# A change to a kernel

A Trainium2 kernel in raw Bass. Each change is traced through the code before it is run; then its result is given, and at the end why.

## The inputs

From the reference program:

~~~python
kernel_name = 'mk_prb_d1_jaxref_r8_18aa20'
~~~

The reference program's inputs, by name, type and shape:

~~~text
L0_attn_x: float32 [2, 1024, 256]
L0_attn_wq_down: float32 [256, 192]
L0_attn_wq_nope: float32 [192, 2048]
L0_attn_wq_rope: float32 [192, 1024]
L0_attn_wkv_down: float32 [256, 64]
L0_attn_wv_up: float32 [64, 3072]
L0_attn_wk_nope: float32 [64, 2048]
L0_attn_wk_rope: float32 [64, 1024]
L0_attn_wo: float32 [3072, 256]
L0_ffn_gate_w: float32 [32, 256]
L0_ffn_w_gate_proj: float32 [32, 96, 256]
L0_ffn_w_up_proj: float32 [32, 96, 256]
L0_ffn_w_down_proj: float32 [32, 256, 96]
~~~

## The kernel

This version passes the check below. Parts that the changes do not touch are left out, as marked.

~~~python
import numpy as np
import concourse.bass as bass
import concourse.mybir as mybir
from contextlib import ExitStack
F32 = mybir.dt.float32
F32R = mybir.dt.float32r
BF16 = mybir.dt.bfloat16
ALU = mybir.AluOpType
ACT = mybir.ActivationFunctionType
AXX, AXXY = mybir.AxisListType.X, mybir.AxisListType.XY
B, T, C = 2, 1024, 256
N = B * T
H, DN, DR = 16, 128, 64
D = DN + DR
QR, KVR = 192, 64
E, I, TOPK = 32, 96, 8
P = 128
NT = N // P
CH = 512
NCH = N // CH
TPC = CH // P
PAIRS = H // 2
SCALE = 1.0 / D ** 0.5
EPS = 1e-5
MASKED = -float(2 ** 120)
IT = E * I // P
PAIRSWAP = [x ^ 1 for x in range(32)]
def ge(engine, semaphore, value):
    if not isinstance(value, int) or value > 0:
        engine.wait_ge(semaphore, value)
def tensors(nc, ctx, specs):
    return [ctx.enter_context(nc.sbuf_tensor(name, shape, dt)) for name, shape, dt in specs]
def fold_nope(nc, raw_a, out):
    qn = raw_a[:, 0:512].rearrange("p (e n) -> p e n", e=2)
    kn = raw_a[:, 512:640].rearrange("p (e n) -> p e n", e=2)
    for part in range(2):
        for at, e in ((0, 1), (64, 0)):
            mm = nc.tensor.matmul(out[:, part * P + at:part * P + at + 64], qn[:, e, part * P:(part + 1) * P],
                                  kn[:, e, :], start=True, stop=True)
    return mm
def prepare(nc, d, keep):
    ctx = ExitStack()
    with ctx:
# ... lines 44 to 50 left out
        ps_t = [[ctx.enter_context(nc.psum_tensor(f"ps_t{h}{k}", [P, CH], F32)) for k in range(2)] for h in range(2)]
        ps_l = [ctx.enter_context(nc.psum_tensor(f"ps_l{k}", [P, CH], F32)) for k in range(3)]
        ps_n = ctx.enter_context(nc.psum_tensor("ps_n", [P, CH], F32))
        sem = lambda name: ctx.enter_context(nc.semaphore(name))
# ... lines 55 to 81 left out
        def _(dve):
            def normalise(g):
# ... lines 84 to 91 left out
                dve.wait_ge(aggregated, TPC * (g + 1))
                nc.vector.tensor_scalar(var[:, q], mv[:, q, 1], EPS, None, ALU.add).then_inc(norm_step, 1)
                dve.wait_ge(std_done, g + 1)
                nc.vector.reciprocal(rinv[:, q], std[:, q]).then_inc(norm_step, 1)
# ... lines 96 to 104 left out
                for t in tiles:
                    nc.vector.tensor_scalar(xn[:, t, :], x[:, t, :], mv[:, t, 0:1], rinv[:, t:t + 1],
                                            ALU.subtract, ALU.mult).then_inc(normed, 1)
            def low_parts(g):
                s = slice(g * CH, (g + 1) * CH)
                b, c = g // 2, g % 2
                cs = slice(c * CH, (c + 1) * CH)
                for count, lo, ps, hi in (
# ... lines 113 to 118 left out
                    if count == 3:
                        nc.vector.scalar_tensor_tensor(lo, ps, SCALE, hi.bitcast(F32), ALU.mult, ALU.subtract).then_inc(lo_done, 1)
                    else:
                        nc.vector.tensor_tensor(lo, ps, hi.bitcast(F32), ALU.subtract).then_inc(lo_done, 1)
            def split_first_weights():
                dve.wait_ge(ahead_loaded, 16 * 5)
                raw = keep["raw_a"][:, 640:1024]
                nc.vector.tensor_copy(keep["rhi"][:, :], raw).then_inc(keep["a_split"], 1)
                dve.wait_ge(folded, 1)
                nc.vector.tensor_copy(keep["lhi"][:, :], ps_t[0][0][:, 0:256]).then_inc(keep["a_split"], 1)
                dve.wait_ge(keep["a_split"], 2)
                nc.vector.tensor_tensor(keep["rlo"][:, :], raw, keep["rhi"][:, :].bitcast(F32), ALU.subtract).then_inc(keep["a_split"], 1)
                nc.vector.tensor_tensor(keep["llo"][:, :], ps_t[0][0][:, 0:256], keep["lhi"][:, :].bitcast(F32), ALU.subtract).then_inc(keep["a_split"], 1)
            for g in range(NCH):
                normalise(g)
# ... lines 134 to 138 left out
        def _(pool):
            nc.gpsimd.memset(keep["yacc"][:, :, :], 0.0).then_inc(y_zeroed, 1)
            pool.wait_ge(y_zeroed, 1)
# ... lines 142 to 144 left out
            def root(g):
                act.wait_ge(norm_step, 6 * g + 1)
                nc.scalar.activation(std[:, g * TPC:(g + 1) * TPC], var[:, g * TPC:(g + 1) * TPC], ACT.Sqrt).then_inc(std_done, 1)
            def take_xT(g):
                act.wait_ge(transposed, 2 * TPC * (g + 1))
                for k in range(2):
                    nc.scalar.activation(xT[:, k, g * CH:(g + 1) * CH], ps_t[g % 2][k][:, :], ACT.Copy).then_inc(xT_ready, 1)
# ... lines 152 to 183 left out
            def turn(g):
                ge(pe, xT_ready, 2 * (g - 1))
                for j in range(TPC):
                    t = g * TPC + j
                    pe.wait_ge(normed, t + 1)
                    for k in range(2):
                        nc.tensor.transpose(ps_t[g % 2][k][:, j * P:(j + 1) * P], xn[:, t, k * P:(k + 1) * P], ident[:, :]).then_inc(transposed, 1)
# ... lines 191 to 215 left out
ROUND = 1024
UNITS = ROUND // CH
SLOTS = 3
UP_AT, DOWN_AT, TW = C, 2 * C, 3 * C
TURN_EXPERTS = SLOTS * P // I
assert TURN_EXPERTS * I == SLOTS * P and IT % SLOTS == 0
def load_routing(sp, d, to, slot, turn, loaded):
    for expert in range(slot * P // I, (slot * P + P - 1) // I + 1):
        first, end = max(0, expert * I - slot * P), min(P, (expert + 1) * I - slot * P)
        source = d["wT"][bass.ds(turn * TURN_EXPERTS + expert, 1), :].broadcast_to([end - first, ROUND])
        sp.dma_start(to[first:end, :], source).then_inc(loaded, 16)
ROUTED = 16 * 2
TILES = T // P
PROLOGUE = ["QR0", "KR0", "QL0", "QR1", "KR1", "QL1"]
STAGE = ["QR0", "Lp", "KR0", "QL0", "QR1", "KR1", "Yp0", "Yp1", "L0", "B", "QL1", "WA", "Y0", "Y1"]
TURNS = {"QR0": "W0", "KR0": "W1", "QL0": "W2", "QR1": "W3"}
SPARE = {"Lp": 0, "QR1": 0, "W3": 0, "KR0": 1, "KR1": 1, "W1": 1}
def misc_order(first=False, last=False):
    got = []
    for b in range(B):
        for name in STAGE:
            if (name in ("B", "WA") and b) or (first and b == 0 and name in ("Lp", "Yp0", "Yp1")):
                continue
            if last and b and name in TURNS:
                got.append((b, TURNS[name]))
                continue
            if last and (name == "WA" or (b and name in PROLOGUE)):
                continue
            got.append((b, name))
    return got
FIRST, LATER, LAST = misc_order(first=True), misc_order(), misc_order(last=True)
AFTER_FIRST = len(PROLOGUE) + len(FIRST)
BEFORE_LAST = AFTER_FIRST + len(LATER) * (PAIRS - 2)
def misc(i, b, name):
    if b is None:
        return PROLOGUE.index(name)
    if isinstance(i, int) and i == 0:
        return len(PROLOGUE) + FIRST.index((b, name))
    if isinstance(i, int) and i == PAIRS - 1:
        return BEFORE_LAST + LAST.index((b, name))
    pos = LATER.index((b, name))
    if isinstance(i, int):
        return AFTER_FIRST + len(LATER) * (i - 1) + pos
    return i * len(LATER) + (AFTER_FIRST - len(LATER) + pos)
def misc_predecessor(i, b, name):
    spare = SPARE.get(name)
    order = FIRST if isinstance(i, int) and i == 0 else LAST if isinstance(i, int) and i == PAIRS - 1 else LATER
    if spare is not None:
        earlier = [x for x in order[:order.index((b, name))] if x[0] == b and SPARE.get(x[1]) == spare]
        return (i, *earlier[-1]) if earlier else None
    earlier = [x for x in order[:order.index((b, name))] if x[1] not in SPARE]
    if earlier:
        return (i, *earlier[-1])
    return (0, None, PROLOGUE[-1]) if isinstance(i, int) and i == 0 else (i - 1, *LATER[-1])
def halves_of(t):
    if t < TPC:
        return [(0, (t + 1) * P)]
    return [(0, (t + 1) * P // 2), ((t + 1) * P // 2, (t + 1) * P // 2)]
def groups_of(t):
    if t < TPC:
        return [range(0, t + 1)]
    return [range(0, (t + 2) // 2), range((t + 2) // 2, t + 1)]
def turns_before(t):
    return t if t < TPC else TPC + 2 * (t - TPC)
TURNS_PER_S = turns_before(TILES)
U = 2 * TILES
def is_first(i):
    return isinstance(i, int) and i == 0
def is_last(i, b=None):
    return isinstance(i, int) and i == PAIRS - 1 and b in (None, B - 1)
def attend(nc, d, keep):
    ctx = ExitStack()
    with ctx:
        khi, klo, kvn = keep["khi"], keep["klo"], keep["kvn"]
        qhi, qlo = ([[ctx.enter_context(nc.sbuf_tensor(f"q{w}{b}{e}", [P, T], F32R)) for e in range(2)] for b in range(B)]
                    for w in ("hi", "lo"))
        cosv, sinv, ident, raw_a, raw_b = (keep[n] for n in ("cosv", "sinv", "ident", "raw_a", "raw_b"))
        ident16, mask16, rhi, rlo, lhi, llo = (keep[n] for n in ("ident16", "mask16", "rhi", "rlo", "lhi", "llo"))
        rest, shifted, top, total = tensors(nc, ctx, [
            ("rest", [P, NT, E], F32), ("shifted", [P, NT, E], F32), ("top", [P, NT, 8], F32), ("total", [P, NT], F32)])
# ... lines 296 to 301 left out
        prob = [[ctx.enter_context(nc.sbuf_tensor(f"prob{par}{e}", [P, (TILES - 1 + par) * P], F32)) for e in range(2)] for par in range(2)]
        pt = [ctx.enter_context(nc.sbuf_tensor(f"pt{par}", [P, 2, TILES - 1 + par, P], F32)) for par in range(2)]
        nm, lsum, linv = tensors(nc, ctx, [("nm", [P, 2], F32), ("lsum", [P, 2, TPC, 2], F32), ("linv", [P, 2, TPC, 2], F32)])
        yacc = keep["yacc"]
        bank = lambda name: ctx.enter_context(nc.psum_tensor(name, [P, CH], F32))
        ps_s = [ctx.enter_context(nc.psum_tensor(f"ps_s{e}", [P, 2, CH], F32)) for e in range(2)]
        ps_t = [bank(f"ps_t{x}") for x in range(2)]
        ps_o, ps_x = bank("ps_o"), bank("ps_x")
        start_banks = dict(zip(PROLOGUE, [ps_t[0], ps_t[1], ps_o, ps_s[1][:, 0, :], ps_s[1][:, 1, :], ps_x]))
        def bank_of(b, name):
            if b is None:
                return start_banks[name]
            return ps_s[SPARE[name]][:, 1, :] if name in SPARE else ps_x
        sem = lambda name: ctx.enter_context(nc.semaphore(name))
        a_loaded, b_loaded = sem("a_loaded"), sem("b_loaded")
        route_step, route_exp = sem("route_step"), sem("route_exp")
        scores_ready, max_done, exp_done, pv_done = sem("scores_ready"), sem("max_done"), sem("exp_done"), sem("pv_done")
        turned, copied = [sem(f"turned{x}") for x in range(2)], [sem(f"copied{x}") for x in range(2)]
        misc_ready = sem("misc_ready")
        a_split, b_split = keep["a_split"], sem("b_split")
        w_rows, w_stored = sem("w_rows"), sem("w_stored")
        rope_in, rope_sin, rope_sum = sem("rope_in"), sem("rope_sin"), sem("rope_sum")
        hi_done, latent_lo, rope_lo = sem("hi_done"), sem("latent_lo"), sem("rope_lo")
        linv_done, widened, rec_copied, on_done, ohi_done, olo_done, y_added = (sem("linv_done"), sem("widened"), sem("rec_copied"), sem("on_done"),
                                                                       sem("ohi_done"), sem("olo_done"), sem("y_added"))
        block = ctx.enter_context(nc.Block())
        def pairs_loop(engine, body):
            body(0)
            with engine.Fori(1, PAIRS - 1) as i:
                body(i)
            body(PAIRS - 1)
        def before_tile(i, b, t, lag=1):
            s = i * 2 + b
            return (s, b, t - lag) if t >= lag else (s - 1, 1 - b, TILES + t - lag)
        def consumed(i, b, name):
            s = 0 if b is None else i * 2 + b
            t = 0 if b is None else s + 1
            if name in ("QR0", "KR0", "QR1", "KR1"):
                return rope_in, t * 8 + 2 * (2 * int(name[2]) + (name[0] == "K")) + 2
            if name in ("QL0", "QL1"):
                return latent_lo, t * 4 + 2 * int(name[2]) + 2
            if name == "WA":
                return a_split, (0 if b is None else i + 1) * 4 + 4
            if name == "B":
                return b_split, i * 2 + 2
            if name in ("L0", "Lp"):
                return rec_copied, s * 2 + (name == "L0")
            if name[0] == "W":
                return w_rows, int(name[1]) + 1
            return y_added, (s * 4 + int(name[1]) + 1 if name[1] != "p" else (s - 1) * 4 + 2 + int(name[2]) + 1)
        @block.sync
        def _(sp):
            with sp.Fori(0, PAIRS - 1) as i:
                sp.wait_ge(a_split, i * 4 + 4)
                sp.dma_start(raw_a[:, :], d["a"][i + 1]).then_inc(a_loaded, 16)
                sp.wait_ge(b_split, i * 2 + 2)
                sp.dma_start(raw_b[:, :], d["b"][i + 1]).then_inc(b_loaded, 16)
            sp.wait_ge(a_loaded, 16 * (PAIRS - 1))
            sp.wait_ge(b_loaded, 16 * (PAIRS - 1))
            sp.wait_ge(rope_sum, 4 * B * PAIRS)
            sp.dma_start(keep["xtf"][:, :, :], d["xT"][:, :, 0:ROUND]).then_inc(keep["xT_loaded"], 16)
            sp.wait_ge(a_split, 4 * PAIRS)
            sp.wait_ge(rope_in, 8 * B * PAIRS)
            for q in range(2):
                sp.dma_start(keep["raw"][q], d["e"][q]).then_inc(keep["w_loaded"][q], 16)
            sp.wait_ge(w_rows, NCH)
            for r in range(N // ROUND):
                sp.dma_start(d["wT"][r * E:(r + 1) * E, :], wst[:, r * ROUND:(r + 1) * ROUND]).then_inc(w_stored, 16)
            sp.dma_start(d["wT"][N // ROUND * E:, :], wst[0:TURN_EXPERTS, 0:ROUND]).then_inc(w_stored, 16)
            sp.wait_ge(w_stored, 16 * (N // ROUND + 1))
# ... lines 372 to 377 left out
        def _(pe):
            def side(i, b, name, products):
                held = None if b is None else misc_predecessor(i, b, name)
                if held is not None:
                    pe.wait_ge(*consumed(*held))
                products(bank_of(b, name)).then_inc(misc_ready, 1)
            def fold_a(i, b, p):
                ge(pe, a_loaded, p * 16)
                side(i, b, "WA", lambda out: fold_nope(nc, raw_a, out))
            def fold_b(i, b):
                ge(pe, b_loaded, i * 16)
                vt = raw_b[:, 0:256].rearrange("p (e h n) -> p e h n", e=2, h=2)
                wo = raw_b[:, 256:1280].rearrange("p (e h n) -> p e h n", e=2, h=2)
                def products(out):
                    for e in range(2):
                        for h in range(2):
                            mm = nc.tensor.matmul(out[64 * e:64 * e + 64, 0:C], vt[:, e, h, :], wo[:, e, h, :], start=h == 0, stop=h == 1)
                    return mm
                side(i, b, "B", products)
            def project(i, b, name, p, to_b):
                c = int(name[2])
                s = slice((2 * to_b + c) * CH, (2 * to_b + c + 1) * CH)
                q1h, q1l, q2, kv = (keep[n][:, s] for n in ("q1hi", "q1lo", "q2", "kv"))
                hi, lo = (lhi, llo) if name[:2] == "QL" else (rhi, rlo)
                if name[:2] == "KR":
                    passes = [(rhi[:, 256:384], kv), (rlo[:, 256:384], kv)]
                else:
                    passes = [(hi[:, 0:P], q1h), (hi[:, 0:P], q1l), (hi[:, P:2 * P], q2), (lo[:, P:2 * P], q2), (lo[:, 0:P], q1h)]
                if name == "QR0" and b != 0:
                    pe.wait_ge(a_split, p * 4 + 4)
                def products(out):
                    for n, (w, x) in enumerate(passes):
                        mm = nc.tensor.matmul(out[:, :], w, x, start=n == 0, stop=n == len(passes) - 1)
                    return mm
                side(i, b, name, products)
            def scores(i, b, t, e, half):
# ... lines 414 to 425 left out
                if t == TPC and half == 1:
                    held = ("KR1" if e else "QR1") if not is_last(i, b) else "W1" if e else "W3"
                    pe.wait_ge(*consumed(i, b, held))
                k0, width = halves[half]
# ... lines 430 to 439 left out
            def turn(s, t, e, g):
                x = g if t >= TPC else e
                before = s * TURNS_PER_S + turns_before(t) + (e if t >= TPC else 0)
                pe.wait_ge(exp_done, s * U + 2 * t + e + 1)
                ge(pe, copied[x], before)
                for at, j in enumerate(groups_of(t)[g]):
                    mm = nc.tensor.transpose(ps_t[x][:, at * P:(at + 1) * P], prob[t % 2][e][:, j * P:(j + 1) * P], ident[:, :])
                mm.then_inc(turned[x], 1)
            def values(s, b, t):
                for x in range(2):
                    pe.wait_ge(copied[x], s * TURNS_PER_S + turns_before(t + 1))
                if t % TPC == 0:
                    ge(pe, on_done, s * 2 + t // TPC)
                at = slice(t % TPC * P, (t % TPC + 1) * P)
                for j in range(t + 1):
                    for e in range(2):
                        mm = nc.tensor.matmul(ps_o[64 * e:64 * e + 64, at], kvn[:, b * 8 + j, :], pt[t % 2][:, e, j, :], start=j == 0, stop=j == t)
                        if j == t:
                            mm.then_inc(pv_done, 1)
            def turn_weights(i, b, name):
                g = int(name[1])
                pe.wait_ge(route_step, 2 * NT + 6)
                def products(out):
                    for j in range(TPC):
                        mm = nc.tensor.transpose(out[0:E, j * P:(j + 1) * P], w2[:, g * TPC + j, :], ident[:, :])
                    return mm
                side(i, b, name, products)
            def spread(out):
                for t in range(TPC):
                    mm = nc.tensor.transpose(out[:, t * P:(t + 1) * P], rec[:, t * P:(t + 1) * P], ident[:, :])
                return mm
            def reciprocals(i, b, name, s, c):
                pe.wait_ge(widened, s * 2 + c + 1)
                side(i, b, name, spread)
            def out_products(out, m):
                cols = slice(m * P, (m + 1) * P)
                nc.tensor.matmul(out[:, :], bhi[:, cols], ohi[:, :], start=True, stop=False)
                nc.tensor.matmul(out[:, :], bhi[:, cols], olo[:, :], start=False, stop=False)
                return nc.tensor.matmul(out[:, :], blo[:, cols], ohi[:, :], start=False, stop=True)
            def project_out(i, b, name, s, c, m):
                pe.wait_ge(b_split, i * 2 + 2 if name[1] != "p" or b else i * 2)
                pe.wait_ge(olo_done, s * 2 + c + 1)
                side(i, b, name, lambda out: out_products(out, m))
            def body(i):
                for b in range(B):
                    s = i * 2 + b
                    earlier = b == 1 or not is_first(i)
                    p = i + 1 if b else i
                    def also(name):
                        if is_last(i, b) and name in PROLOGUE:
                            if name in TURNS:
                                turn_weights(i, b, TURNS[name])
                        elif name == "B":
                            if b == 0:
                                fold_b(i, b)
                        elif name == "WA":
                            if b == 0 and not is_last(i):
                                fold_a(i, b, i + 1)
                        elif name == "Lp":
                            if earlier:
                                reciprocals(i, b, name, s - 1, 1)
                        elif name == "L0":
                            reciprocals(i, b, name, s, 0)
                        elif name[:2] == "Yp":
                            if earlier:
                                project_out(i, b, name, s - 1, 1, int(name[2]))
                        elif name[0] == "Y":
                            project_out(i, b, name, s, 0, int(name[1]))
                        else:
                            project(i, b, name, p, 1 - b)
                    for t in range(TILES):
                        sp, _, tp = before_tile(i, b, t)
                        def turns(e):
                            if earlier or t > 0:
                                for g in range(len(groups_of(tp))):
                                    turn(sp, tp, e, g)
                        def products():
                            if earlier or t > 1:
                                values(*before_tile(i, b, t, 2))
                        if t == 0:
# ... lines 520 to 523 left out
                            turns(1)
                            also("QR0")
                        elif t == 1:
                            scores(i, b, t, 0, 0)
# ... lines 528 to 552 left out
                        else:
# ... lines 554 to 561 left out
                            scores(i, b, t, 1, 1)
                            also(("B", "WA", "Y1")[t - TPC - 1])
            for name in PROLOGUE:
                project(0, None, name, 0, 0)
            pairs_loop(pe, body)
            s, t = 2 * PAIRS - 1, TILES - 1
            for g in range(2):
                turn(s, t, 0, g)
# ... lines 570 to 573 left out
            pe.wait_ge(y_added, s * 4 + 2)
            spread(ps_x).then_inc(misc_ready, 1)
            values(s, 1, t)
            pe.wait_ge(olo_done, 2 * s + 2)
            for m, out in enumerate((ps_x, ps_t[0])):
                out_products(out, m).then_inc(misc_ready, 1)
        @block.scalar
        def _(act):
            def exponent(s, t, e):
                u = s * U + 2 * t + e
                act.wait_ge(max_done, u + 1)
                before, old = (s, t - 2) if t >= 2 else (s - 1, t + TILES - 2)
                taken = before * TURNS_PER_S + turns_before(old) + 1
                if old >= TPC:
                    ge(act, turned[1], taken + e)
                else:
                    ge(act, turned[e], taken)
                halves = halves_of(t)
                width = halves[0][1]
                nc.scalar.activation(prob[t % 2][e][:, 0:len(halves) * width].rearrange("p (h k) -> p h k", k=width),
                                     ps_s[e][:, 0:len(halves), 0:width], ACT.Exp, bias=nm[:, e:e + 1],
                                     accum_out=lsum[:, t // TPC, t % TPC, e:e + 1]).then_inc(exp_done, 1)
            def take_turned(s, t, e, g):
                before = s * TURNS_PER_S + turns_before(t) + (e if t >= TPC else 0)
                blocks = groups_of(t)[g]
                act.wait_ge(turned[0], before + 1)
                ge(act, pv_done, 2 * (s * TILES + t - 1))
                nc.scalar.activation(pt[t % 2][:, e, blocks[0]:blocks[-1] + 1, :].rearrange("p j q -> p (j q)"),
                                     ps_t[0][:, 0:len(blocks) * P], ACT.Copy).then_inc(copied[0], 1)
            def widen(s, c):
                act.wait_ge(linv_done, s * 2 + c + 1)
                ge(act, on_done, s * 2 + c)
                nc.scalar.activation(rec[:, :].rearrange("p (n o) -> p n o", o=64),
                                     linv[:, c, :, :].rearrange("p t (e o) -> p (t e) o", o=1).broadcast_to([P, 2 * TPC, 64]),
                                     ACT.Copy).then_inc(widened, 1)
            def take_reciprocals(n, ps):
                act.wait_ge(misc_ready, n + 1)
                nc.scalar.activation(rec[:, :], ps[:, :], ACT.Copy).then_inc(rec_copied, 1)
            def latent_hi(i, b, c, to_b):
                act.wait_ge(misc_ready, misc(i, b, f"QL{c}") + 1)
                ps = bank_of(b, f"QL{c}")
                cs = slice(c * CH, (c + 1) * CH)
                nc.scalar.activation(qhi[to_b][1][0:64, cs], ps[0:64, :], ACT.Copy).then_inc(hi_done, 1)
                nc.scalar.activation(qhi[to_b][0][64:P, cs], ps[64:P, :], ACT.Copy).then_inc(hi_done, 1)
            def rope_hi(s, c, to_b, which=(0, 1)):
                cs = slice(c * CH, (c + 1) * CH)
                for k in which:
                    g, to = 2 * c + k, khi if k else qhi
                    act.wait_ge(rope_sum, s * 4 + g + 1)
                    nc.scalar.activation(to[to_b][0][0:64, cs], t1[0:64, g, :], ACT.Copy).then_inc(hi_done, 1)
                    nc.scalar.activation(to[to_b][1][64:P, cs], t1[64:P, g, :], ACT.Copy).then_inc(hi_done, 1)
            def out_hi(s, c, last_y):
                act.wait_ge(on_done, s * 2 + c + 1)
                if last_y is not None:
                    act.wait_ge(misc_ready, last_y + 1)
                nc.scalar.activation(ohi[:, :], on[:, :], ACT.Copy).then_inc(ohi_done, 1)
            def store_turned(i, b, g):
                act.wait_ge(misc_ready, misc(i, b, f"W{g}") + 1)
                act.wait_ge(rope_lo, 8 * B * PAIRS)
                nc.scalar.activation(wst[:, g * CH:(g + 1) * CH], bank_of(b, f"W{g}")[0:E, :], ACT.Copy).then_inc(w_rows, 1)
            def body(i):
                for b in range(B):
                    s = i * 2 + b
                    earlier = b == 1 or not is_first(i)
                    more = not is_last(i, b)
                    for t in range(TILES):
                        sp, _, tp = before_tile(i, b, t)
                        has = earlier or t > 0
                        if t == TPC + 1:
                            widen(s, 0)
                        if has and t != 1:
                            take_turned(sp, tp, 0, 0)
                        exponent(s, t, 0)
                        if t == 1 and earlier:
                            take_reciprocals(misc(i, b, "Lp"), bank_of(b, "Lp"))
                        if has and t == 1:
                            take_turned(sp, tp, 0, 0)
                        if t == TPC + 1:
                            take_reciprocals(misc(i, b, "L0"), bank_of(b, "L0"))
                        if more and t == 2:
                            latent_hi(i, b, 0, 1 - b)
                        if more and t == TPC + 2:
                            latent_hi(i, b, 1, 1 - b)
                        if has and (t == 0 or t > TPC):
                            take_turned(sp, tp, 1, 0)
                        exponent(s, t, 1)
                        if t == 0 and earlier:
                            widen(s - 1, 1)
                        if t == 3 and earlier:
                            last = misc(i, 0, "Y1") if b else misc(i, 0, "QR0") - 1
                            out_hi(s - 1, 1, last)
                        if more and t in (TPC, TPC + 1):
                            rope_hi(s + 1, 0, 1 - b, (t - TPC,))
                        if t == TPC + 2:
                            out_hi(s, 0, misc(i, b, "Yp1") if earlier else None)
                        if more and t == TILES - 1:
                            rope_hi(s + 1, 1, 1 - b)
                        if not more and t < 4:
                            store_turned(i, b, t)
                        if not more and t in (4, 5):
                            act.wait_ge(keep["xT_loaded"], 16)
                            nc.scalar.activation(keep["xhi"][t - 4][:, 0:ROUND], keep["xtf"][:, t - 4, :], ACT.Copy).then_inc(keep["x_hi"], 1)
                        if not more and t == TILES - 1:
                            act.wait_ge(keep["w_loaded"][0], 16)
                            nc.scalar.activation(keep["whi"][0], keep["raw"][0], ACT.Copy).then_inc(keep["expert_hi"], 1)
                        if t == TILES - 1 and is_first(i) and b == 0:
                            act.wait_ge(route_step, NT + 1)
                            nc.scalar.activation(shifted[:, :, :], shifted[:, :, :], ACT.Exp).then_inc(route_exp, 1)
            for c in range(2):
                latent_hi(0, None, c, 0)
                rope_hi(0, c, 0)
            pairs_loop(act, body)
            s, t = 2 * PAIRS - 1, TILES - 1
            take_turned(s, t, 0, 0)
            widen(s, 1)
            take_turned(s, t, 1, 0)
            take_reciprocals(BEFORE_LAST + len(LAST), ps_x)
            out_hi(s, 1, BEFORE_LAST + len(LAST) - 1)
        @block.vector
        def _(dve):
            def rope_products(i, b, name, s):
                c = int(name[2])
                g = 2 * c + (name[0] == "K")
                ps = bank_of(b, name)
                ge(dve, rope_lo, (s - 1) * 8 + 2 * g + 2)
                dve.wait_ge(misc_ready, misc(i, b, name) + 1)
                nc.vector.tensor_tensor(t1[:, g, :], ps[:, :], cosv[:, c * CH:(c + 1) * CH], ALU.mult).then_inc(rope_in, 1)
                nc.vector.stream_shuffle(sh[:, g, :], ps[:, :], PAIRSWAP).then_inc(rope_in, 1)
            def latent_low(i, b, c, s, to_b):
                ps = bank_of(b, f"QL{c}")
                cs = slice(c * CH, (c + 1) * CH)
                dve.wait_ge(hi_done, s * 12 + 6 * c + 2)
                nc.vector.tensor_tensor(qlo[to_b][1][0:64, cs], ps[0:64, :], qhi[to_b][1][0:64, cs].bitcast(F32),
                                        ALU.subtract).then_inc(latent_lo, 1)
                nc.vector.tensor_tensor(qlo[to_b][0][64:P, cs], ps[64:P, :], qhi[to_b][0][64:P, cs].bitcast(F32),
                                        ALU.subtract).then_inc(latent_lo, 1)
            def split_a(i, b, p):
                ge(dve, a_loaded, p * 16)
                nc.vector.tensor_copy(rhi[:, :], raw_a[:, 640:1024]).then_inc(a_split, 1)
                dve.wait_ge(misc_ready, misc(i, b, "WA") + 1)
                nc.vector.tensor_copy(lhi[:, :], ps_x[:, 0:256]).then_inc(a_split, 1)
                dve.wait_ge(a_split, p * 4 + 2)
                nc.vector.tensor_tensor(rlo[:, :], raw_a[:, 640:1024], rhi[:, :].bitcast(F32), ALU.subtract).then_inc(a_split, 1)
                nc.vector.tensor_tensor(llo[:, :], ps_x[:, 0:256], lhi[:, :].bitcast(F32), ALU.subtract).then_inc(a_split, 1)
            def split_b(i, b):
                dve.wait_ge(misc_ready, misc(i, b, "B") + 1)
                nc.vector.tensor_copy(bhi[:, :], ps_x[:, 0:256]).then_inc(b_split, 1)
                dve.wait_ge(b_split, i * 2 + 1)
                nc.vector.tensor_tensor(blo[:, :], ps_x[:, 0:256], bhi[:, :].bitcast(F32), ALU.subtract).then_inc(b_split, 1)
            def maximum(s, t, e):
                halves = halves_of(t)
                dve.wait_ge(scores_ready, s * U + 2 * t + e + 1)
                nc.vector.tensor_reduce(out=nm[:, e:e + 1], in_=ps_s[e][:, 0:len(halves), 0:halves[0][1]], axis=AXXY, op=ALU.max,
                                        negate=True).then_inc(max_done, 1)
            def take_turned(s, t, e, g):
                before = s * TURNS_PER_S + turns_before(t) + (e if t >= TPC else 0)
                blocks = groups_of(t)[g]
                dve.wait_ge(turned[1], before + 1)
                ge(dve, pv_done, 2 * (s * TILES + t - 1))
                nc.vector.tensor_copy(pt[t % 2][:, e, blocks[0]:blocks[-1] + 1, :].rearrange("p j q -> p (j q)"),
                                      ps_t[1][:, 0:len(blocks) * P]).then_inc(copied[1], 1)
            def invert(s, c):
                dve.wait_ge(exp_done, s * U + (c + 1) * 2 * TPC)
                ge(dve, rec_copied, s * 2 + c - 1)
                nc.vector.reciprocal(linv[:, c, :, :], lsum[:, c, :, :]).then_inc(linv_done, 1)
            def normalise(s, c):
                dve.wait_ge(rec_copied, s * 2 + c + 1)
                dve.wait_ge(pv_done, 2 * (s * TILES + (c + 1) * TPC))
                ge(dve, olo_done, s * 2 + c)
                nc.vector.tensor_tensor(on[:, :], ps_o[:, :], rec[:, :], ALU.mult).then_inc(on_done, 1)
            def add_out(n, ps, s, b, c, m):
                dve.wait_ge(misc_ready, n + 1)
                ge(dve, y_added, s * 4 + 2 * c + m - 4)
                at = slice(b * T + c * CH, b * T + (c + 1) * CH)
                nc.vector.tensor_tensor(yacc[:, m, at], yacc[:, m, at], ps[:, :], ALU.add).then_inc(y_added, 1)
            def rotate_first():
                for g in range(2):
                    dve.wait_ge(rope_in, 2 * g + 2)
                    nc.vector.tensor_tensor(sh[:, g, :], sh[:, g, :], sinv[:, 0:CH], ALU.mult).then_inc(rope_sin, 1)
                for g in range(2):
                    dve.wait_ge(rope_sin, g + 1)
                    nc.vector.tensor_tensor(t1[:, g, :], t1[:, g, :], sh[:, g, :], ALU.add).then_inc(rope_sum, 1)
            def body(i):
                for b in range(B):
                    s = i * 2 + b
                    earlier = b == 1 or not is_first(i)
                    more = not is_last(i, b)
                    for t in range(TILES):
                        sp, _, tp = before_tile(i, b, t)
                        has = earlier or t > 0
                        if more and t == 1:
                            rope_products(i, b, "QR0", s + 1)
                        if more and t == 2:
                            rope_products(i, b, "KR0", s + 1)
                        if more and t == 3:
                            latent_low(i, b, 0, s + 1, 1 - b)
                        if more and t == TPC:
                            rope_products(i, b, "KR1", s + 1)
                        if t == TPC + 1 and earlier:
                            add_out(misc(i, b, "Yp1"), ps_x, s - 1, 1 - b, 1, 1)
                        if t == TPC + 2 and b == 0:
                            split_b(i, b)
                        if t == TPC + 3 and b == 0 and not is_last(i):
                            split_a(i, b, i + 1)
                        maximum(s, t, 0)
                        if has and (t == 0 or t > TPC):
                            take_turned(sp, tp, 0, 1)
                        if t == 0 and earlier:
                            invert(s - 1, 1)
                        if more and t == 3:
                            rope_products(i, b, "QR1", s + 1)
                        if t == TPC:
                            invert(s, 0)
                            if earlier:
                                add_out(misc(i, b, "Yp0"), ps_x, s - 1, 1 - b, 1, 0)
                        if t == TPC + 1:
                            normalise(s, 0)
                        if more and t == TPC + 2:
                            latent_low(i, b, 1, s + 1, 1 - b)
                        if t == TPC + 3:
                            add_out(misc(i, b, "Y0"), ps_x, s, b, 0, 0)
                        if t == 0:
                            maximum(s, t, 1)
                            if has:
                                take_turned(sp, tp, 1, 1)
                        else:
# ... lines 800 to 803 left out
                            maximum(s, t, 1)
                        if t == 1 and earlier:
                            normalise(s - 1, 1)
                        if t == TILES - 1:
                            add_out(misc(i, b, "Y1"), ps_x, s, b, 0, 1)
                        if is_first(i) and b == 0 and t in (5, 6, 7):
                            route_choice(t - 5)
                        if is_first(i) and b == 1 and t == 5:
                            route_weights()
            def route_choice(part):
                if part == 0:
                    for t in range(NT):
                        nc.vector.max(top[:, t, :], logits[:, t, :]).then_inc(route_step, 1)
                elif part == 1:
                    dve.wait_ge(route_step, NT)
                    nc.vector.tensor_tensor(shifted[:, :, :], logits[:, :, :], top[:, :, 0:1].broadcast_to([P, NT, E]),
                                            ALU.subtract).then_inc(route_step, 1)
                else:
                    for t in range(NT):
                        nc.vector.match_replace(rest[:, t, :], top[:, t, :], logits[:, t, :], MASKED * 64).then_inc(route_step, 1)
            def route_weights():
# ... lines 825 to 834 left out
                nc.vector.tensor_tensor(w2[:, :, :], rest[:, :, :], total[:, :].rearrange("p (n o) -> p n o", o=1).broadcast_to([P, NT, E]),
                                        ALU.mult).then_inc(route_step, 1)
            rope_products(0, None, "QR0", 0)
            rope_products(0, None, "KR0", 0)
            rotate_first()
            latent_low(0, None, 0, 0, 0)
            rope_products(0, None, "QR1", 0)
            rope_products(0, None, "KR1", 0)
            latent_low(0, None, 1, 0, 0)
            pairs_loop(dve, body)
            s, t = 2 * PAIRS - 1, TILES - 1
            n = BEFORE_LAST + len(LAST)
            invert(s, 1)
            take_turned(s, t, 0, 1)
            take_turned(s, t, 1, 1)
            dve.wait_ge(keep["expert_hi"], 1)
            nc.vector.tensor_tensor(keep["wlo"][0], keep["raw"][0], keep["whi"][0].bitcast(F32), ALU.subtract).then_inc(keep["expert_lo"], 1)
            normalise(s, 1)
            dve.wait_ge(ohi_done, s * 2 + 2)
            nc.vector.tensor_tensor(olo[:, :], on[:, :], ohi[:, :].bitcast(F32), ALU.subtract).then_inc(olo_done, 1)
            for m, ps in enumerate((ps_x, ps_t[0])):
                add_out(n + 1 + m, ps, s, 1, 1, m)
        @block.gpsimd
        def _(pool):
            def rope_sum_of(s, g):
                c = g // 2
                pool.wait_ge(rope_in, s * 8 + 2 * g + 2)
                nc.gpsimd.tensor_tensor(sh[:, g, :], sh[:, g, :], sinv[:, c * CH:(c + 1) * CH], ALU.mult).then_inc(rope_sin, 1)
                pool.wait_ge(rope_sin, s * 4 + g + 1)
                nc.gpsimd.tensor_tensor(t1[:, g, :], t1[:, g, :], sh[:, g, :], ALU.add).then_inc(rope_sum, 1)
            def rope_low(s, g, to_b, before):
                c = g // 2
                cs = slice(c * CH, (c + 1) * CH)
                hi, lo = (khi, klo) if g % 2 else (qhi, qlo)
                pool.wait_ge(*before)
                if before[0] is not rope_sum:
                    pool.wait_ge(rope_sum, s * 4 + g + 1)
                pool.wait_ge(hi_done, s * 12 + 6 * c + 2 + 2 * (g % 2 + 1))
                for e, rows in ((0, slice(0, 64)), (1, slice(64, P))):
                    ge(pool, rope_lo, s * 8 + 2 * g + e)
                    nc.gpsimd.tensor_tensor(lo[to_b][e][rows, cs], t1[rows, g, :], hi[to_b][e][rows, cs].bitcast(F32),
                                            ALU.subtract).then_inc(rope_lo, 1)
                pool.wait_ge(rope_lo, s * 8 + 2 * g + 2)
            def out_low(s, c):
                pool.wait_ge(ohi_done, s * 2 + c + 1)
                nc.gpsimd.tensor_tensor(olo[:, :], on[:, :], ohi[:, :].bitcast(F32), ALU.subtract).then_inc(olo_done, 1)
            def body(i):
                for b in range(B):
                    s = i * 2 + b
                    earlier = b == 1 or not is_first(i)
                    more = not is_last(i, b)
                    if more:
                        rope_sum_of(s + 1, 0)
                        rope_sum_of(s + 1, 1)
                    if earlier:
                        out_low(s - 1, 1)
                    if more:
                        rope_sum_of(s + 1, 2)
                        rope_sum_of(s + 1, 3)
                        rope_low(s + 1, 0, 1 - b, (rope_sum, s * 4 + 8))
                        rope_low(s + 1, 1, 1 - b, (rope_sum, s * 4 + 8))
                    else:
                        for k in range(2):
                            pool.wait_ge(keep["x_hi"], k + 1)
                            nc.gpsimd.tensor_tensor(keep["xlo"][k][:, 0:ROUND], keep["xtf"][:, k, :],
                                                    keep["xhi"][k][:, 0:ROUND].bitcast(F32), ALU.subtract).then_inc(keep["x_lo"], 1)
                    out_low(s, 0)
                    if more:
                        rope_low(s + 1, 2, 1 - b, (olo_done, s * 2 + 1))
                        rope_low(s + 1, 3, 1 - b, (olo_done, s * 2 + 1))
            for g in (2, 3):
                rope_sum_of(0, g)
            for g in range(4):
                rope_low(0, g, 0, (rope_sum, 4))
            pairs_loop(pool, body)
def mix(nc, d, keep, out):
    ctx = ExitStack()
    with ctx:
        yacc, w2, ident = keep["yacc"], keep["w2"], keep["ident"]
        xtf, xhi, xlo = (keep[name] for name in ("xtf", "xhi", "xlo"))
        raw, whi, wlo, routing = (list(keep[name]) for name in ("raw", "whi", "wlo", "routing"))
        for held, name, width, dt in ((raw, "raw", TW, F32), (whi, "whi", TW, F32R), (wlo, "wlo", TW, F32R),
                                      (routing, "routing", ROUND, F32)):
            for q in range(len(held), SLOTS):
                held.append(ctx.enter_context(nc.sbuf_tensor(f"{name}{q}", [P, width], dt))[:, :])
# ... lines 920 to 923 left out
        bank = lambda name: ctx.enter_context(nc.psum_tensor(name, [P, CH], F32))
        ps_y = [[bank(f"ps_y{m}{c}") for c in range(UNITS)] for m in range(2)]
        ps_g, ps_u, ps_t = bank("ps_g"), bank("ps_u"), [bank(f"ps_tr{k}") for k in range(2)]
        sem = lambda name: ctx.enter_context(nc.semaphore(name))
# ... lines 928 to 935 left out
        UR = IT * UNITS
        ROUNDS = N // ROUND
        TR = ROUND // P
        xv = d["x"].rearrange("(n p) c -> p n c", p=P)
        ov = out.rearrange("(n p) c -> p n c", p=P)
        def tiles_loop(engine, body):
            body(0)
            with engine.Fori(1, IT // SLOTS) as i:
                body(i)
# ... lines 945 to 977 left out
        def _(pe):
            def down(r, i, q, c, first):
                pe.wait_ge(h_lo, i * (SLOTS * UNITS) + (r * UR + q * UNITS + c + 1))
                if first:
                    ge(pe, y_summed, (r - 1) * 4 + 2 * c + 2 if r else 0)
                for m in range(2):
                    cols = slice(DOWN_AT + m * P, DOWN_AT + (m + 1) * P)
                    nc.tensor.matmul(ps_y[m][c][:, :], whi[q][:, cols], hh[:, c, :], start=first, stop=False, skip_group_check=True)
                    nc.tensor.matmul(ps_y[m][c][:, :], whi[q][:, cols], hl[:, c, :], start=False, stop=False, skip_group_check=True)
                    mm = nc.tensor.matmul(ps_y[m][c][:, :], wlo[q][:, cols], hh[:, c, :], start=False, stop=True, skip_group_check=True)
                mm.then_inc(down_done, 1)
            def turn_back(r, c):
                pe.wait_ge(y_summed, r * 4 + 2 * c + 2)
                for t in range(c * TPC, (c + 1) * TPC):
                    ge(pe, y_final, r * TR + t - t % 2 - 2)
                    for m in range(2):
                        mm = nc.tensor.transpose(ps_t[t // 2 % 2][:, (t % 2) * C + m * P:(t % 2) * C + (m + 1) * P],
                                                 yacc[:, m, r * ROUND + t * P:r * ROUND + (t + 1) * P], ident[:, :])
                    mm.then_inc(y_transposed, 1)
            for r in range(ROUNDS):
                pe.wait_ge(x_lo, 2 * r + 2)
                def body(i):
                    for q in range(SLOTS):
                        for c in range(UNITS):
# ... lines 1002 to 1006 left out
                            for out_ps, w0, done in ((ps_g, 0, gate_ready), (ps_u, UP_AT, up_ready)):
                                if done is up_ready:
                                    ge(pe, h_done, n)
                                for k in range(2):
# ... lines 1011 to 1032 left out
            def split_x(r):
                act.wait_ge(x_loaded, 16 * (r + 1))
                for k in range(2):
                    nc.scalar.activation(xhi[k][:, r * ROUND:(r + 1) * ROUND], xtf[:, k, :], ACT.Copy).then_inc(x_hi, 1)
            def split_weights(turn, q, n):
                act.wait_ge(w_loaded[q], turn * 16 + 16)
                ge(act, down_done, n * UNITS - UNITS * (SLOTS - 1))
                nc.scalar.activation(whi[q], raw[q], ACT.Copy).then_inc(expert_hi, 1)
# ... lines 1041 to 1056 left out
        def _(dve):
            def split_x(r):
                for k in range(2):
                    dve.wait_ge(x_hi, 2 * r + k + 1)
                    at = slice(r * ROUND, (r + 1) * ROUND)
                    nc.vector.tensor_tensor(xlo[k][:, at], xtf[:, k, :], xhi[k][:, at].bitcast(F32), ALU.subtract).then_inc(x_lo, 1)
            def split_weights(q, n):
                dve.wait_ge(expert_hi, n + 1)
                nc.vector.tensor_tensor(wlo[q], raw[q], whi[q].bitcast(F32), ALU.subtract).then_inc(expert_lo, 1)
            def add_residual(r, c):
                dve.wait_ge(res_loaded, 16)
                for t in range(c * TPC, (c + 1) * TPC, 2):
                    dve.wait_ge(y_transposed, r * TR + t + 2)
                    for h in range(2):
                        n = r * TR + t + h
                        nc.vector.tensor_tensor(yout[:, n, :], xres[:, n, :], ps_t[t // 2 % 2][:, h * C:(h + 1) * C], ALU.add).then_inc(y_final, 1)
# ... lines 1073 to 1100 left out
        def _(pool):
            for r in range(ROUNDS):
                def body(i):
                    for q in range(SLOTS):
                        for c in range(UNITS):
                            n = i * (SLOTS * UNITS) + (r * UR + q * UNITS + c)
                            pool.wait_ge(h_hi, n + 1)
                            ge(pool, down_done, n - 1)
                            nc.gpsimd.tensor_tensor(hl[:, c, :], hf[:, c, :], hh[:, c, :].bitcast(F32), ALU.subtract).then_inc(h_lo, 1)
                tiles_loop(pool, body)
def build(nc, d, out):
    ctx = ExitStack()
    with ctx:
        keep = {}
        for name, shape, dt in (("ident", [P, P], F32), ("w2", [P, NT, E], F32), ("yacc", [P, 2, N], F32),
# ... lines 1116 to 1118 left out
            keep[name] = ctx.enter_context(nc.sbuf_tensor(name, shape, dt))
# ... lines 1120 to 1124 left out
        for name in ("xT_loaded", "x_hi", "x_lo", "expert_hi", "expert_lo"):
            keep[name] = ctx.enter_context(nc.semaphore(name))
        keep["routing_loaded"] = [ctx.enter_context(nc.semaphore(f"routing_loaded{q}")) for q in range(SLOTS)]
        keep["w_loaded"] = [ctx.enter_context(nc.semaphore(f"w_loaded{q}")) for q in range(SLOTS)]
        with ExitStack() as inner:
            for name, shape, dt in (("kvn", [P, NT, KVR], F32), ("logits", [P, NT, E], F32),
                                    ("raw_mask", [P, P], F32), ("raw_b", [96, 1280], F32),
                                    ("ident16", [P, P], BF16), ("mask16", [P, P], BF16),
                                    ("rhi", [P, 384], F32R), ("rlo", [P, 384], F32R), ("lhi", [P, 256], F32R), ("llo", [P, 256], F32R)):
                keep[name] = inner.enter_context(nc.sbuf_tensor(name, shape, dt))
            for w in ("khi", "klo"):
                keep[w] = [[keep["keys0"][:, 2 * (w == "klo") + e, :] for e in range(2)]]
                keep[w] += [[inner.enter_context(nc.sbuf_tensor(f"{w}{b}{e}", [P, T], F32R)) for e in range(2)] for b in range(1, B)]
            keep["a_split"] = inner.enter_context(nc.semaphore("a_split"))
# ... lines 1139 to 1141 left out
def laid_out(inputs):
# ... lines 1143 to 1174 left out
    pair_rows = np.tile(np.repeat(np.arange(DR // 2), 2), 2)
    cos = np.cos(freqs).astype(np.float32)[pair_rows]
    sin = np.sin(freqs).astype(np.float32)[pair_rows] * np.where(np.arange(P) % 2, 1, -1).astype(np.float32)[:, None]
    mask = np.where(np.arange(P)[:, None] > np.arange(P)[None, :], MASKED, 0.0).astype(np.float32)
    return {
# ... lines 1180 to 1183 left out
def kernel(**inputs):
    import concourse.bacc as bacc
    from concourse.bass_utils import run_bass_kernel_spmd
    nc = bacc.Bacc("TRN2", target_bir_lowering=False, num_devices=1)
    arrays = {f"in_{k}": v for k, v in laid_out(inputs).items()}
    d = {k[3:]: nc.dram_tensor(k, v.shape, mybir.dt.from_np(v.dtype), kind="ExternalInput").ap() for k, v in arrays.items()}
    d["xT"] = nc.dram_tensor("xT_scratch", [P, 2, N], F32, kind="Internal").ap()
    d["wT"] = nc.dram_tensor("wT_scratch", [N // ROUND * E + TURN_EXPERTS, ROUND], F32, kind="Internal").ap()
    out = nc.dram_tensor("out_0", [N, C], F32, kind="ExternalOutput").ap()
    build(nc, d, out)
    r = run_bass_kernel_spmd(nc, [arrays], core_ids=[0])
    return r.results[0]["out_0"].reshape(B, T, C)
~~~

## The check

Each version is built for the chip and then run in the instruction-level simulator with its race detector on. The run must end, and the outputs must be finite and agree with the reference within bounds. A version can fail by a data race, a semaphore race, a deadlock, NaN or inf, wrong values, a read of memory that it has not written, or a refusal by the build. The simulator fills memory that was never written with NaN and refuses most reads of bytes that still belong to an earlier tile.

## Change 1, to the kernel above

~~~diff
--- before.py
+++ after.py
@@ -341,7 +341,7 @@
             if name in ("QL0", "QL1"):
                 return latent_lo, t * 4 + 2 * int(name[2]) + 2
             if name == "WA":
-                return a_split, (0 if b is None else i + 1) * 4 + 4
+                return a_split, (0 if b is None else i + 1) * 4 + 2
             if name == "B":
                 return b_split, i * 2 + 2
             if name in ("L0", "Lp"):
@@ -639,10 +639,11 @@
                     for t in range(TILES):
                         sp, _, tp = before_tile(i, b, t)
                         has = earlier or t > 0
-                        if t == TPC + 1:
-                            widen(s, 0)
                         if has and t != 1:
                             take_turned(sp, tp, 0, 0)
+                        if t == 2 and earlier:
+                            last = misc(i, 0, "Y1") if b else misc(i, 0, "QR0") - 1
+                            out_hi(s - 1, 1, last)
                         exponent(s, t, 0)
                         if t == 1 and earlier:
                             take_reciprocals(misc(i, b, "Lp"), bank_of(b, "Lp"))
@@ -650,6 +651,10 @@
                             take_turned(sp, tp, 0, 0)
                         if t == TPC + 1:
                             take_reciprocals(misc(i, b, "L0"), bank_of(b, "L0"))
+                        if t == TPC:
+                            widen(s, 0)
+                        if more and t == TILES - 1:
+                            rope_hi(s + 1, 1, 1 - b, (0, 1) if is_last(i) else (0,))
                         if more and t == 2:
                             latent_hi(i, b, 0, 1 - b)
                         if more and t == TPC + 2:
@@ -659,15 +664,12 @@
                         exponent(s, t, 1)
                         if t == 0 and earlier:
                             widen(s - 1, 1)
-                        if t == 3 and earlier:
-                            last = misc(i, 0, "Y1") if b else misc(i, 0, "QR0") - 1
-                            out_hi(s - 1, 1, last)
                         if more and t in (TPC, TPC + 1):
                             rope_hi(s + 1, 0, 1 - b, (t - TPC,))
                         if t == TPC + 2:
                             out_hi(s, 0, misc(i, b, "Yp1") if earlier else None)
-                        if more and t == TILES - 1:
-                            rope_hi(s + 1, 1, 1 - b)
+                        if earlier and t == 1 and more:
+                            rope_hi(s, 1, b, (1,))
                         if not more and t < 4:
                             store_turned(i, b, t)
                         if not more and t in (4, 5):
@@ -708,13 +710,14 @@
                 nc.vector.tensor_tensor(qlo[to_b][0][64:P, cs], ps[64:P, :], qhi[to_b][0][64:P, cs].bitcast(F32),
                                         ALU.subtract).then_inc(latent_lo, 1)
             def split_a(i, b, p):
+                dve.wait_ge(misc_ready, misc(i, b, "WA") + 1)
+                nc.vector.tensor_copy(lhi[:, :], ps_x[:, 0:256]).then_inc(a_split, 1)
+                dve.wait_ge(a_split, p * 4 + 1)
+                nc.vector.tensor_tensor(llo[:, :], ps_x[:, 0:256], lhi[:, :].bitcast(F32), ALU.subtract).then_inc(a_split, 1)
                 ge(dve, a_loaded, p * 16)
                 nc.vector.tensor_copy(rhi[:, :], raw_a[:, 640:1024]).then_inc(a_split, 1)
-                dve.wait_ge(misc_ready, misc(i, b, "WA") + 1)
-                nc.vector.tensor_copy(lhi[:, :], ps_x[:, 0:256]).then_inc(a_split, 1)
-                dve.wait_ge(a_split, p * 4 + 2)
+                dve.wait_ge(a_split, p * 4 + 3)
                 nc.vector.tensor_tensor(rlo[:, :], raw_a[:, 640:1024], rhi[:, :].bitcast(F32), ALU.subtract).then_inc(a_split, 1)
-                nc.vector.tensor_tensor(llo[:, :], ps_x[:, 0:256], lhi[:, :].bitcast(F32), ALU.subtract).then_inc(a_split, 1)
             def split_b(i, b):
                 dve.wait_ge(misc_ready, misc(i, b, "B") + 1)
                 nc.vector.tensor_copy(bhi[:, :], ps_x[:, 0:256]).then_inc(b_split, 1)
@@ -885,10 +888,10 @@
                     more = not is_last(i, b)
                     if more:
                         rope_sum_of(s + 1, 0)
-                        rope_sum_of(s + 1, 1)
                     if earlier:
                         out_low(s - 1, 1)
                     if more:
+                        rope_sum_of(s + 1, 1)
                         rope_sum_of(s + 1, 2)
                         rope_sum_of(s + 1, 3)
                         rope_low(s + 1, 0, 1 - b, (rope_sum, s * 4 + 8))
~~~

### Trace

1. Hunks in order.
 - `consumed("WA")`: the `a_split` target drops from 4(i+1)+4 to 4(i+1)+2. It guards reuse of `ps_x`.
 - Scalar: `widen(s, 0)` (`rec`, `linv`, `widened`) moves from the head of t=5 to t=4 after `exponent(s, 4, 0)`.
 - Scalar: `out_hi(s - 1, 1, last)` (`ohi`, `on`, `ohi_done`) moves from the end of t=3 to t=2 before `exponent(s, 2, 0)`.
 - Scalar: `rope_hi(s+1, 1, ..)` at t=7 moves ahead of `exponent(s, 7, 1)` and covers k=0 only unless `is_last(i)`. k=1 (`khi` columns 512:1024, `t1[:, 3]`, `hi_done`) goes to t=1 of the next stage.
 - Vector `split_a`: order becomes lhi, llo, rhi, rlo, with waits at 4p+1 and 4p+3.
 - Pool: `rope_sum_of(s+1, 1)` moves behind `out_low(s-1, 1)`.

2. `a_split` counts. `split_first_weights` leaves 4. In pair i, p=i+1. For i=0: lhi makes 5, the wait is 4p+1=5, llo makes 6, rhi makes 7, the wait is 4p+3=7, rlo makes 8. For i=3 (p=4) the values run 17, 18, 19, 20; for i=6 (p=7), 29 to 32. All increments come from the Vector queue, which is strict FIFO, so each value names one instruction.

3. Is `ps_x` free at +2? Y0 of b=0 has predecessor WA, so it waits for 4(i+1)+2=6 at i=0. That value needs llo complete, and lhi and llo are the only readers of `ps_x` in `split_a`. rhi and rlo read `raw_a` and `rhi`. No bank conflict with Y0. In the last pair WA is absent and the predecessor becomes QL1.

4. Are weights overwritten under the PE? All four writes now follow `misc_ready` for WA, which comes after QL1 in `STAGE`. Matmuls complete in program order, so QR1, KR1 and QL1 have read their operands. The next consumer, QR0 at b=1, still waits `a_split` 4p+4. The reload of `raw_a` waits 4i+4, now reached by rlo, the last reader of `raw_a`; the PE fold preceded it through `misc_ready`. Closed.

5. `hi_done` counts for the data of stage s+1: latent 0 at t=2 gives +2, rope c=0 k=0 at t=4 +4, k=1 at t=5 +6, latent 1 at t=6 +8, rope c=1 k=0 at t=7 +10. k=1 at t=1 of the next stage gives +12, before that stage's `latent_hi` at t=2. So `latent_low`'s targets 12s+2 and 12s+8 and `rope_low`'s 12s+4, +6, +10 and +12 keep naming the same writes.

6. Does every stage get its k=1 exactly once? s=0: the prologue does both, and body(0), b=0 has `earlier` false. s=1: deferred to i=0, b=1, t=1. s=2: from i=0, b=1 into the loop's i=1, b=0. s=14: from i=6, b=1 into i=7, b=0, where `more` is true. s=15: i=7, b=0 takes `(0, 1)` at t=7, and b=1 has `more` false. `store_turned` waits `rope_lo` 128, which needs `hi_done` 192; that is issued in the earlier stage, so no cycle.

7. Is `t1[:, 3]` overwritten before the late copy? KR1 writes it at t=4 of stage s, after `ge(dve, rope_lo, s*8+8)`. That count comes from `rope_low(s, 3)`, which waited `hi_done` 12s+12, the late copy. For s=1: `rope_lo` 16 needs `hi_done` 24. Ordered. At t=1 the Vector engine writes only g=0.

8. Who reads `khi[b][..., 512:1024]` first? Tiles 0 to 3 use `(t + 1) * P` keys, at most 512. Tile 4 spans 640 keys. The waits inside `scores` are in the left-out lines 414-425, so whether tile 4 waits for the full `rope_lo` and tile 0 only for the first half cannot be read. If tile 0 or 1 waited for all eight counts, Scalar could not reach the late copy and a hang would follow. The g order of the counts, the c=0 pair then the c=1 pair, permits a split wait, but nothing printed proves it. The old readers of those bytes belong to stage s-2 and are long finished.

9. Pool progress in stage s: `rope_low(s, 3)` (tail of the previous body) needs Scalar t=1. `rope_sum_of(s+1, 0)` needs Vector QR0 at t=1. `out_low(s-1, 1)` needs `out_hi` at t=2. Sum 1 needs KR0 at t=2, sum 2 QR1 at t=3, sum 3 KR1 at t=4. KR0's guard is `rope_lo` 8s+4 and QR1's 8s+6; neither needs the deferred copy, since `rope_low(s, 2)` asks for 12s+10. Scalar asks for sum 1 at t=5, after its own `out_hi` at t=2. No cycle in the printed lines.

10. `out_hi` at t=2 waits `on_done` 2s. `normalise(s-1, 1)` runs on Vector at t=1 after `maximum(s, 1, 1)` and needs `rec_copied` 2s (Scalar t=1), `pv_done` 16s and `olo_done` 2s-1. Could `pv_done` be too late? `take_turned(s, 1, 0, 0)`, just ahead on Scalar, already waits `pv_done` 2(8s+1-1)=16s, so nothing new is asked of the PE. `olo_done` 2s-1 comes from `out_low(s-1, 0)`, ahead of `rope_low(s, 3)` on Pool.

11. Overwrite of `ohi`: matmul readers Y0 and Y1 finish by the `last` wait (misc (i-1,1,Y1) for b=0, (i,0,Y1) for b=1). The Pool reader finishes because `normalise` waited `olo_done` 2s-1 before `on_done`. `olo` is rewritten only after `ohi_done`, so it inherits both. Closed.

12. `widen(s, 0)` at t=4 waits `linv_done` 2s+1. `invert(s, 0)` follows `maximum(s, 4, 0)` on Vector and needs `exp_done` 16s+8, tiles 0 to 3, all issued earlier. It precedes `maximum(s, 4, 1)`, so Scalar is not holding its own producer. Vector's KR1 in front of it needs `rope_lo` 8s+8, fed at t=1. `rec` is free through `on_done` 2s, which covers `normalise(s-1, 1)`; the PE transpose of `rec` for Lp preceded `take_reciprocals`.

13. `rope_hi` at t=7, k=0, waits `rope_sum` 4(s+1)+3; for i=7, k=1 waits 64. Both need only KR1 and QR1 products from t≤4, so standing before `exponent(s, 7, 1)` makes no cycle. The scratch load waiting on `rope_sum` 64 falls after stage 14's late copy, since sum 64 requires KR1 behind `rope_lo` 120.

14. Weighing: the `hi_done` counts keep naming the same writes, and the moved work has its producers ahead of it. The riskiest new access is the late `khi` copy of `t1[:, 3]`; its overwrite is closed by `ge(dve, rope_lo, (s - 1) * 8 + 2 * g + 2)`. The remaining doubt is the unseen wait in `scores`. The forecast is a pass.

Verdict before the run: it passes the check (chance of passing: 83 in 100).

### Result

The version passed the check.

## Why change 1 passed

A near version deadlocked:

~~~text
DeadlockException: Deadlock detected!
simulate(): machine quiescent with 14 timeline(s) still parked — deadlock:
  Core 0: ACT waits for PL, PL waits for ACT.
  The program has branches, so an instruction said to be still to come may never run.
  Core 0: ACT is stuck at I-3988 (Activation, kernel.py:633): rope_lo (Sem156) is 126 and must be >= 128. PL I-5582 (TensorTensor, kernel.py:878) would add 1, but comes 1 instruction after I-5581, where PL is stuck; 1 more instruction would add to it.
[cut]
~~~

From that version to this one:

~~~diff
--- before.py
+++ after.py
@@ -655,5 +655,5 @@
                             widen(s, 0)
                         if more and t == TILES - 1:
-                            rope_hi(s + 1, 1, 1 - b, (0,))
+                            rope_hi(s + 1, 1, 1 - b, (0, 1) if is_last(i) else (0,))
                         if more and t == 2:
                             latent_hi(i, b, 0, 1 - b)
@@ -669,5 +669,5 @@
                         if t == TPC + 2:
                             out_hi(s, 0, misc(i, b, "Yp1") if earlier else None)
-                        if earlier and t == 1:
+                        if earlier and t == 1 and more:
                             rope_hi(s, 1, b, (1,))
                         if not more and t < 4:
~~~

The place most easily broken is the last stage, s=15. There `store_turned` runs on Scalar at t=0 and waits `rope_lo` for 8 * B * PAIRS = 128. The last two of those counts come from Pool's `rope_low(15, 3)`, which first waits `hi_done` for 12*15+12 = 192. Scalar itself makes 192 with the k=1 half of `rope_hi(15, 1, ..)`. `(0, 1) if is_last(i) else (0,)` issues that half at t=7 of stage 14, ahead of the wait, and `and more` keeps stage 15 from issuing it again.

The near version issued `(0,)` there and left k=1 for t=1 of stage 15, behind `store_turned` at t=0 on the same queue. Its message shows ACT stuck with `rope_lo` at 126, needing 128, and PL waiting for ACT. 126 is 8*15+6, so exactly the g=3 pair is missing. PL at I-5581 is likely the `hi_done` wait. The message does not name that semaphore, nor `store_turned`, but that is the only printed Scalar code that waits on `rope_lo`.

For stages 1 to 14 the deferral is harmless: `ge(dve, rope_lo, (s - 1) * 8 + 2 * g + 2)` holds KR1's rewrite of `t1[:, 3]` until the late copy has been used. The deciding rule comes from the code: Scalar's queue is in order, so a wait must not stand before the instruction that feeds it.

On a chip. No chip run of this version is shown, and a pass in the simulator leaves that open.

The trace in hindsight. The forecast was right. Step 6 decided it: it placed both halves of stage 15 at t=7 of stage 14 and tied `rope_lo` 128 to `hi_done` 192, the cycle that the near version ran into. Step 8 rested on the left-out lines of `scores` and on a guess that its waits are split by half. The pass settles, for the simulator, that tile 0 does not hang on the late copy and that tile 4 does not race with it.

To carry over. When a producer is deferred into the next loop stage, check the peeled last stage: any wait there on the same in-order queue that depends on the deferred work, even through another engine, must still come after it.
